# A change to a kernel

A Trainium2 kernel in raw Bass. Each change is traced through the code before it is run; then its result is given, and at the end why.

## The inputs

The reference program's inputs, by name, type and shape:

~~~text
x: float32 [64, 64, 1024]
itok_B_8_3872: int32 [64]
itok_B_0_7: int32 [64]
itok_B_0_2: int32 [64]
condB_codebook: float32 [64]
L0_cond_log_dt: float32 [64]
L0_cond_C: float32 [64, 64, 2]
L0_cond_log_A_real: float32 [64, 64]
L0_cond_A_imag: float32 [64, 64]
L0_cond_D: float32 [64]
L1_cond_W: float32 [1024, 1024]
L1_cond_Wr: float32 [8, 1024]
L1_cond_A: float32 [8, 16, 1024]
L1_cond_B: float32 [8, 1024, 16]
L2_cond_W: float32 [1024, 1024]
L2_cond_lora_A: float32 [5, 1024, 32]
L2_cond_lora_B_w: float32 [1024, 32]
L3_cond_weight: float32 [1024, 1024]
L3_cond_scale_log: float32 [1024, 8, 1]
L3_cond_lora_A: float32 [64, 1024]
L3_cond_lora_B: float32 [1024, 64]
~~~

## The kernel

This version passes the check below. Parts that the changes do not touch are left out, as marked.

~~~python
from contextlib import ExitStack
import math
import concourse.bass as bass
from concourse import mybir
F32 = mybir.dt.float32
F32R = mybir.dt.float32r
I32 = mybir.dt.int32
U32 = mybir.dt.uint32
ALU = mybir.AluOpType
ACT = mybir.ActivationFunctionType
AX_X = mybir.AxisListType.X
P = 128
BANK = 512
MAGIC = 12582912.0
LN2_HI, LN2_LO = 0.693145751953125, 1.42860682030941723e-6
TWO_PI = (6.28125, 0.0019350051879882812, 3.0199157663446e-07)
BIG = 3.0e38
def resid_stack_kernel(nc, x, lengths, languages, labels, codebook, log_dt, C_ri, log_A_real, A_imag, D_skip,
                       W1, Wr, A_lang, B_lang, W2, A_lab, B_lab, W3, scale_log, A3_lora, B3_lora, out):
    B, H, L = x.shape
    N = A_imag.shape[1]
    NC = L // P
    E, R, _ = A_lang.shape
    ER = E * R
    NL, _, RL = A_lab.shape
    LR = NL * RL
    R3 = A3_lora.shape[0]
    K_CODES = codebook.shape[0]
    HB = 2
    TILES = H // HB
    SPAN = 32
    LOWC = ER + E + LR
    C_H, C_LOG, C_LOW = L, L + ER, L + ER + E
    MW = L + LOWC
    EW = L + ER
    KP = P + L
    assert (B, N, ER, LR, HB * B, L // SPAN) == (64, 64, 128, 160, P, SPAN)
    MT = EW // P
    kpad = nc.dram_tensor("kpad", [H, 2, KP], F32, kind="Internal").ap()
    cursor = [(nc.sbuf_base + 31) // 32 * 32]
    def place(name, shape, dt, at=None):
        off = cursor[0] if at is None else at
        size = 4 * math.prod(shape[1:])
        t = nc.alloc_sbuf_tensor_at(name, shape, dt, offset=off)
        cursor[0] = off + (size + 31) // 32 * 32
        return t
    QUARTERS = 4
    QO = L // QUARTERS
    QT_TILES = QO // P
    QCOLS = QT_TILES * L
# ... lines 51 to 64 left out
    QT = place("QT", [P, NC, EW], F32)
    region_lowrank = cursor[0]
    LAp = place("LAp", [P, MT, LR], F32)
    AT = place("AT", [P, NC, ER + E], F32)
# ... lines 69 to 73 left out
    region_q = cursor[0]
    vq = place("vq", [P, QT_TILES, L], F32)
    dq = [place(f"dq{n}", [P, QT_TILES, L], F32) for n in range(2)]
    step_t = place("step_t", [P, 2, 1024], F32)
    qq = [place(f"quant{q}", [P, QT_TILES, L], F32) for q in range(QUARTERS)]
    tau = place("tau", [P, K_CODES + 1], F32)
    cb = place("cb", [P, K_CODES], F32)
# ... lines 81 to 85 left out
    half_pi = place("half_pi", [P, 1], F32)
    scale3 = place("scale3", [P, NC, NC], F32)
    inv_scale3 = place("inv_scale3", [P, NC, NC], F32)
    assert cursor[0] <= nc.sbuf_usable_end, cursor[0]
    E1 = place("E1", [P, NC, EW], F32, at=region_m)
    A2 = place("A2", [P, NC, L], F32)
    LA = place("LA", [P, NC, NL, RL], F32)
# ... lines 93 to 103 left out
    HH = H // 2
# ... lines 105 to 135 left out
    X = place("X", [P, L], F32, at=after_kernels)
    Xr = place("Xr", [P, NC, P], F32)
    toep = [place(f"toep{hh}", [P, 2, L], F32R) for hh in range(HB)]
    assert cursor[0] <= nc.sbuf_usable_end
    xT = place("xT", [P, NC, P], F32, at=region_carry)
    xrh = place("xrh", [P, NC, P], F32R)
    xrl = place("xrl", [P, NC, P], F32R)
    x0h = place("x0h", [P, NC, P], F32R)
    x0l = place("x0l", [P, NC, P], F32R)
    O = place("O", [P, L], F32)
    gsm = place("gsm", [P, 8, E], F32)
    gidx = place("gidx", [P, E], U32)
    hg = place("hg", [P, E, R], F32)
    hgTh = place("hgTh", [P, P], F32R)
    hgTl = place("hgTl", [P, P], F32R)
    lowm = place("lowm", [P, NL, RL], F32)
    low3 = place("low3", [P, 3, RL], F32)
    lowTs = place("lowTs", [3 * RL, P], F32R)
    assert cursor[0] <= after_kernels
    with ExitStack() as ctx:
        bank = [ctx.enter_context(nc.psum_tensor(f"bank{n}", [P, BANK], F32)) for n in range(8)]
        def sem(name):
            return ctx.enter_context(nc.semaphore(name))
        ld_kgen, ld_codes, ld_ids, ld_d = sem("ld_kgen"), sem("ld_codes"), sem("ld_ids"), sem("ld_d")
        ld_b3, ld_rank, ld_w1, ld_blang, ld_la = sem("ld_b3"), sem("ld_rank"), sem("ld_w1"), sem("ld_blang"), sem("ld_la")
        ld_w2, ld_w3 = [sem("ld_w2a"), sem("ld_w2b")], [sem(f"ld_w3_tile{t}") for t in range(QT_TILES)]
        kpad_stored = sem("kpad_stored")
        consts_ready, pool_step, bw_ready, e1_ready, a2_ready = (
            sem("consts_ready"), sem("pool_step"), sem("bw_ready"), sem("e1_ready"), sem("a2_ready"))
        dve_step, act_step, stage_full, stage_free = sem("dve_step"), sem("act_step"), sem("stage_full"), sem("stage_free")
        places_ready, sel_ready, early_done = sem("places_ready"), sem("sel_ready"), sem("early_done")
        nat_rem, nat_sin, nat4_ready = sem("nat_rem"), sem("nat_sin"), sem("nat4_ready")
        tab_rem, tab_sin, tab_ready = sem("tab_rem"), sem("tab_sin"), sem("tab_ready")
        kf_ready, kh_ready, kl_ready = sem("kf_ready"), sem("kh_ready"), sem("kl_ready")
        b3_hi, b3_lo = sem("b3_hi"), sem("b3_lo")
        quant_init, quant_done, v_used = sem("quant_init"), sem("quant_done"), sem("v_used")
        qt_full, qt_free, a3_ready = sem("qt_full"), sem("qt_free"), sem("a3_ready")
        m_full, m_taken, m_lo, lowrank_hi, lowrank_lo = sem("m_full"), sem("m_taken"), sem("m_lo"), sem("lowrank_hi"), sem("lowrank_lo")
        passed = {e: sem(f"waits_passed_{e}") for e in ("dve", "pool")}
        def hold(eng, name):
            eng.sem_inc(passed[name], 1)
        def deltas(q):
            return [("delta", q, n) for n in range(2 * QT_TILES)]
        TABLES_AT = [(1, 7), (2, 0), (2, 6), (2, 9)]
        KERNELS_AT = (QUARTERS - 1, 5)
        order = [("b3t", 0), ("b3t", 1), ("codesT",)] + deltas(0) + [("w2t", 0, 0), ("w2t", 0, 1)]
        between = {0: [("codes",)], 1: [("nat4",), ("at", 0), ("at", 1), ("wrt",)], 2: deltas(1), 5: deltas(2), NC - 1: deltas(3)}
        for kt in range(NC):
            if kt + 1 < NC:
                order += [("w2t", kt + 1, 0), ("w2t", kt + 1, 1)]
            order += [("qt", kt)] + between.get(kt, [])
        order += [("a3", 0, n) for n in range(4)] + [("lap", mt) for mt in range(MT)]
        for q in range(QUARTERS):
            for mt in range(MT + 1):
                if (q, mt) == KERNELS_AT:
                    order += [("kern", g) for g in range(4)]
                order += [("m", q, mt)]
                if q + 1 < QUARTERS and mt in (2, 4, 6, 8):
                    order += [("a3", q + 1, mt // 2 - 1)]
        jobs = [j for j in order if j[0] not in ("qt", "m")]
        jobno = {j: n for n, j in enumerate(jobs)}
        mno = {j: n for n, j in enumerate(j for j in order if j[0] == "m")}
        def stage(j):
            return bank[jobno[j] % 2]
        def m_parts(q, mt):
            cols = slice(q * QO, (q + 1) * QO)
            if mt == MT:
                return slice(0, 3 * RL), R2s[:, cols], None
            if mt == NC:
                return slice(0, P), R1h[:, cols], R1l[:, cols]
            return slice(0, P), Mh[:, mt, cols], Ml[:, mt, cols]
        x_loaded, xr_copied, out_stored = sem("x_loaded"), sem("xr_copied"), sem("out_stored")
        toep_loaded = [sem("toep0_loaded"), sem("toep1_loaded")]
        def load_x(i):
            for hh in range(HB):
                nc.sync.dma_start(X[hh * B:(hh + 1) * B, :],
                             bass.AP(x.tensor, (HB * i + hh) * L, [[H * L, B], [1, L]])).then_inc(x_loaded, 16)
        def load_toep(i, hh):
            src = bass.AP(kpad.tensor, (HB * i + hh) * 2 * KP + 1, [[1, P], [KP, 2], [1, L]])
            nc.sync.dma_start(toep[hh][:, :, :].bitcast(F32), src).then_inc(toep_loaded[hh], 16)
        def reverse(i):
            nc.gpsimd.wait_ge(x_loaded, 32 * i + 32)
            hold(nc.gpsimd, "pool")
            nc.gpsimd.tensor_copy(Xr[:, :, :], X[:, :].rearrange("p (c l) -> p c l", c=NC)[:, :, ::-1]).then_inc(xr_copied, 1)
        with nc.Block() as block:
            @block.sync
            def _(sp):
# ... lines 223 to 225 left out
                sp.dma_start(cb[:, :], bass.AP(codebook.tensor, 0, [[0, P], [1, K_CODES]])).then_inc(ld_codes, 16)
                sp.dma_start(scale3[:, :, :], scale_log.rearrange("(t p) g a -> p t (g a)", p=P)).then_inc(ld_codes, 16)
                sp.dma_start(logs[:, 0:1], log_dt.rearrange("(h a) -> h a", a=1)).then_inc(ld_kgen, 16)
                sp.dma_start(logs[:, 1:1 + N], log_A_real).then_inc(ld_kgen, 16)
# ... lines 230 to 233 left out
                def load_w2(ot):
                    sp.dma_start(W2s[:, ot % 2, :], W2[ot * P:(ot + 1) * P, :]).then_inc(ld_w2[ot % 2], 16)
                def load_w3(q, t):
                    sp.dma_start(vq[:, t, :], W3[q * QO + t * P:q * QO + (t + 1) * P, :]).then_inc(ld_w3[t], 16)
                load_w2(0)
                load_w2(1)
                for it in range(NC):
                    sp.dma_start(E1[:, it, L:EW].rearrange("p (e r) -> p e r", e=E),
                                 B_lang[:, it * P:(it + 1) * P, :].rearrange("e o r -> o e r")).then_inc(ld_blang, 16)
                for t in range(QT_TILES):
                    load_w3(0, t)
                sp.dma_start(len_i[:, :], bass.AP(lengths.tensor, 0, [[0, P], [1, B]])).then_inc(ld_ids, 16)
# ... lines 246 to 257 left out
                def next_w3(q):
                    for t in range(QT_TILES):
                        sp.wait_ge(v_used, QT_TILES * (q - 1) + t + 1)
                        load_w3(q, t)
                for ot in range(2, NC):
                    sp.wait_ge(stage_full, jobno[("w2t", ot - 2, 1)] + 1)
                    load_w2(ot)
                    if ot == 5:
                        next_w3(1)
                for q in range(2, QUARTERS):
                    next_w3(q)
                sp.wait_ge(tab_ready, 2)
                load_x(0)
                for part, t, ready in ((0, Kh, kh_ready), (1, Kl, kl_ready)):
                    sp.wait_ge(ready, 1)
                    sp.dma_start(bass.AP(kpad.tensor, part * KP + P, [[SPAN, SPAN], [2 * KP, H], [1, SPAN]]),
                                 t[:, :, :].bitcast(F32)).then_inc(kpad_stored, 16)
                sp.wait_ge(kpad_stored, 48)
                for hh in range(HB):
                    load_toep(0, hh)
            @block.gpsimd
            def _(pool):
                n_step = [0]
                def step(ins):
                    n_step[0] += 1
                    ins.then_inc(pool_step, 1)
                    pool.wait_ge(pool_step, n_step[0])
                step(pool.memset(ident[:, :], 0.0))
                pool.memset(half_pi[:, :], math.pi / 2)
                pool.memset(zpad[:, :, :], 0.0)
                for t, pattern, multiplier in ((mrow[:, :], [[1, SPAN]], 0), (iota[:, :], [[1, K_CODES]], 0),
                                               (lidx[:, :, :], [[P, NC], [0, B]], 1)):
                    pool.iota(t, pattern=pattern, base=0, channel_multiplier=multiplier, allow_small_or_imprecise_dtypes=True)
                pool.affine_select(out=ident[:, :], in_=ident[:, :], compare_op=ALU.not_equal, fill=1.0, base=0,
                                   pattern=[[-1, P]], channel_multiplier=1).then_inc(consts_ready, 1)
                pool.wait_ge(consts_ready, 1)
                def finish_quarter(q):
                    for t in range(QT_TILES):
                        pool.wait_ge(v_used, QT_TILES * q + t + 1)
                        rounded = qq[q][:, t, :].rearrange("p (g k) -> p g k", g=NC)
                        step(pool.tensor_tensor(rounded, rounded, scale3[:, q * QT_TILES + t, :].unsqueeze(2).broadcast_to([P, NC, P]), ALU.mult))
                    pool.tensor_tensor(qq[q][:, :, :], qq[q][:, :, :], dq[q % 2][:, :, :], ALU.add).then_inc(quant_done, 1)
                pool.wait_ge(ld_w1, 16 * NC)
                for it in range(NC):
                    d = E1[:, it, it * P:(it + 1) * P]
                    pool.tensor_tensor(d, d, ident[:, :], ALU.add).then_inc(e1_ready, 1)
                for it in range(NC):
                    pool.wait_ge(stage_free, jobno[("w2t", it, it // 4)] + 1)
                    d = A2[:, it, it * P:(it + 1) * P]
                    pool.tensor_tensor(d, d, ident[:, :], ALU.add).then_inc(a2_ready, 1)
                    if it == 0:
                        pool.wait_ge(ld_blang, 16 * NC)
                        pool.tensor_scalar(E1[:, :, L:EW], E1[:, :, L:EW], 2.0, None, ALU.mult).then_inc(e1_ready, 1)
                    if it == 1:
                        pool.wait_ge(ld_rank, 48)
                        for n in range(3):
                            pool.tensor_scalar(Bw3[:, :, n * RL:(n + 1) * RL], BwIn[:, :, :], 0.5, None, ALU.mult).then_inc(bw_ready, 1)
                    if it == NC - 3:
                        finish_quarter(0)
                finish_quarter(1)
                for j in order:
                    name, *which = j
                    if j == ("lap", MT - 1):
                        pool.wait_ge(lowrank_hi, 3)
                        pool.tensor_tensor(Ml[:, :, C_H:C_LOW], AT[:, :, :], Mh[:, :, C_H:C_LOW].bitcast(F32), ALU.subtract).then_inc(lowrank_lo, 1)
                        pool.tensor_tensor(Ml[:, :, C_LOW:MW], LAp[:, 0:NC, :], Mh[:, :, C_LOW:MW].bitcast(F32), ALU.subtract).then_inc(lowrank_lo, 1)
                        pool.tensor_tensor(BLl[:, :], LAp[:, NC, :], BLh[:, :].bitcast(F32), ALU.subtract).then_inc(lowrank_lo, 1)
                    elif name == "a3" and which[0] == which[1]:
                        q = which[0]
                        pool.wait_ge(stage_free, jobno[j] + 1)
                        for t in range(QT_TILES):
                            d = A3[q % 2][:, q * QT_TILES + t, t * P:(t + 1) * P]
                            pool.tensor_tensor(d, d, ident[:, :], ALU.add).then_inc(a3_ready, 1)
                    elif name == "m":
                        q, mt = which
                        n = mno[j]
                        pool.wait_ge(m_taken, n + 1)
                        rows, hi, lo = m_parts(q, mt)
                        if mt == MT:
                            rows = slice(2 * RL, 3 * RL)
                            lo = hi = hi[2 * RL:3 * RL, :]
                            pool.wait_ge(m_lo, n)
                            pool.wait_ge(a3_ready, QT_TILES * min(q + 2, QUARTERS))
                        pool.tensor_tensor(lo, m32[rows, n % 2, :], hi.bitcast(F32), ALU.subtract).then_inc(m_lo, 1)
                        if mt == MT:
                            pool.wait_ge(m_lo, n + 1)
                        if j == ("m", 0, 4):
                            finish_quarter(2)
                        if j == ("m", QUARTERS - 1, 6):
                            reverse(0)
            @block.tensor
            def _(pe):
                pe.wait_ge(consts_ready, 1)
                def several(j, count, one):
                    if jobno[j] >= 2:
                        pe.wait_ge(stage_free, jobno[j] - 1)
                    for n in range(count):
                        last = one(stage(j), n)
                    last.then_inc(stage_full, 1)
                def b3t(g):
                    if g == 0:
                        pe.wait_ge(ld_b3, 64)
                    several(("b3t", g), 4, lambda ps, n: pe.transpose(
                        ps[0:2 * R3, n * P:(n + 1) * P], B3n[:, 4 * g + n, :, :].rearrange("p n r -> p (n r)"), ident[:, :]))
                def delta(q, n):
                    t, half = n // 2, n % 2
                    if q == 0 and n == 0:
                        pe.wait_ge(b3_lo, 2)
                    o = (q * QT_TILES + t) * P
                    cols = slice(half * BANK, (half + 1) * BANK)
                    factors = ((B3s[:, o:o + P], A3hh[:, cols]), (B3s[0:R3, o:o + P], A3lo[:, cols]))
                    several(("delta", q, n), 2, lambda ps, m: pe.matmul(ps[:, :], *factors[m], start=(m == 0), stop=(m == 1)))
                def w2t(ot, half):
                    if half == 0:
                        pe.wait_ge(ld_w2[ot % 2], 16 * (ot // 2 + 1))
                    several(("w2t", ot, half), 4, lambda ps, n: pe.transpose(
                        ps[:, n * P:(n + 1) * P], W2s[:, ot % 2, (4 * half + n) * P:(4 * half + n + 1) * P], ident[:, :]))
                def codes_t():
                    pe.wait_ge(places_ready, 1)
                    src = (cbw[:, 3, :], tau[:, 0:K_CODES], cb[:, :])
                    several(("codesT",), 3, lambda ps, n: pe.transpose(ps[0:K_CODES, n * P:(n + 1) * P], src[n], ident[:, :]))
                def codes():
                    pe.wait_ge(sel_ready, 1)
                    several(("codes",), 2, lambda ps, n: pe.matmul(ps[:, n * K_CODES:(n + 1) * K_CODES], codesT[:, 1 + n, :], sel[:, :],
                                                                    start=True, stop=True))
                def nat4_t():
                    pe.wait_ge(nat4_ready, 1)
                    several(("nat4",), 4, lambda ps, n: pe.transpose(ps[:, n * H:(n + 1) * H], nat4[:, n, :], ident[0:H, 0:H]))
                def at(g):
                    if g == 0:
                        pe.wait_ge(ld_rank, 48)
                    several(("at", g), 4, lambda ps, n: pe.transpose(
                        ps[:, n * P:(n + 1) * P], A_nat[:, (4 * g + n) * P:(4 * g + n + 1) * P], ident[:, :]))
                def wrt():
                    several(("wrt",), NC, lambda ps, c: pe.transpose(ps[:, c * E:(c + 1) * E], Wr_nat[:, c * P:(c + 1) * P], ident[0:E, 0:E]))
                def qt(kt):
                    if kt == 0:
                        pe.wait_ge(e1_ready, NC)
                    pe.wait_ge(a2_ready, kt + 1)
                    pe.wait_ge(stage_free, jobno[("w2t", kt, 1)] + 1)
                    if kt >= 2:
                        pe.wait_ge(qt_free, kt - 1)
                    s = 2 + 3 * (kt % 2)
                    for n, (a, b) in enumerate(((0, BANK), (BANK, L), (L, EW))):
                        if kt == 0 and a == L:
                            pe.wait_ge(e1_ready, NC + 1)
                        for it in range(NC):
                            last = pe.matmul(bank[s + n][:, 0:b - a], A2[:, it, kt * P:(kt + 1) * P], E1[:, it, a:b],
                                             start=(it == 0), stop=(it == NC - 1))
                    last.then_inc(qt_full, 1)
                def lap(mt):
                    if mt == 0:
                        pe.wait_ge(ld_la, 16 * NC)
                    several(("lap", mt), NC, lambda ps, it: pe.matmul(
                        ps[:, 0:LR], E1[:, it, mt * P:(mt + 1) * P], LA[:, it, :, :].rearrange("p l r -> p (l r)"),
                        start=(it == 0), stop=(it == NC - 1)))
                def a3(q, n):
                    if n == 0:
                        pe.wait_ge(quant_done, q + 1)
                    several(("a3", q, n), 2 * QT_TILES, lambda ps, m: pe.transpose(
                        ps[:, m * P:(m + 1) * P], qq[q][:, m % QT_TILES, (2 * n + m // QT_TILES) * P:(2 * n + m // QT_TILES + 1) * P], ident[:, :]))
                def kern(g):
                    if g == 0:
                        pe.wait_ge(tab_ready, 2)
                    several(("kern", g), 16, lambda ps, n: pe.matmul(ps[0:SPAN, n * SPAN:(n + 1) * SPAN], Ut[:, 16 * g + n, :], Vt[:, 16 * g + n, :],
                                                                      start=True, stop=True))
                def m(q, mt):
                    n = mno[("m", q, mt)]
                    if mt == 0:
                        pe.wait_ge(stage_free, jobno[("a3", q, 3)] + 1)
                        pe.wait_ge(a3_ready, QT_TILES * (q + 1))
                        if q == 0:
                            pe.wait_ge(qt_free, NC)
                            pe.wait_ge(bw_ready, 3)
                    if n >= 6:
                        pe.wait_ge(m_taken, n - 5)
                    rows = 3 * RL if mt == MT else P
                    for kt in range(NC):
                        lhs = Bw3[:, kt, :] if mt == MT else QT[:, kt, mt * P:(mt + 1) * P]
                        last = pe.matmul(bank[2 + n % 6][0:rows, 0:QO], lhs, A3[q % 2][:, kt, :], start=(kt == 0), stop=(kt == NC - 1))
                    last.then_inc(m_full, 1)
                do = dict(b3t=b3t, delta=delta, w2t=w2t, codesT=codes_t, codes=codes, nat4=nat4_t, at=at, wrt=wrt, qt=qt, lap=lap,
                          a3=a3, kern=kern, m=m)
                for name, *which in order:
                    do[name](*which)
            @block.scalar
            def _(act):
                n_step = [0]
                def step(ins):
                    n_step[0] += 1
                    ins.then_inc(act_step, 1)
                    act.wait_ge(act_step, n_step[0])
                def take(j, out, in_, scale=1.0):
                    act.wait_ge(stage_full, jobno[j] + 1)
                    act.activation(out, in_, ACT.Copy, scale=scale).then_inc(stage_free, 1)
                def table(k):
                    act.wait_ge(tab_rem, k + 1)
                    rem, sine = ((rem_v, sin_v), (rem_u, sin_u))[k % 2]
                    step(act.activation(sine[:, :, :], rem[:, :, :], ACT.Sin, scale=0.5))
                    step(act.activation(rem[:, :, :], rem[:, :, :], ACT.Abs))
                    act.activation(rem[:, :, :], rem[:, :, :], ACT.Sin, bias=half_pi[:, 0:1], scale=-0.5)
                    if k % 2 == 0:
                        act.activation(mag_v[:, :, :], expo[:, :, :], ACT.Exp).then_inc(tab_sin, 1)
                    else:
                        act.activation(expo[:, :, :], expo[:, :, :], ACT.Exp, scale=float(SPAN)).then_inc(tab_sin, 1)
                def nat_sine():
                    act.wait_ge(nat_rem, 1)
                    act.wait_ge(consts_ready, 1)
                    step(act.activation(nat[:, 4, :], nat[:, 3, :], ACT.Sin, scale=0.5))
                    step(act.activation(nat[:, 5, :], nat[:, 3, :], ACT.Abs))
                    act.activation(nat[:, 6, :], nat[:, 5, :], ACT.Sin, bias=half_pi[0:H, 0:1], scale=-0.5).then_inc(nat_sin, 1)
                def init_quarter(q):
                    act.activation(qq[q][:, :, :].rearrange("p t k -> p (t k)"), cb[:, 0:1].to_broadcast([P, QCOLS]), ACT.Copy).then_inc(quant_init, 1)
                for j in order:
                    name, *which = j
                    if name == "b3t":
                        take(j, B3raw[:, which[0] * BANK:(which[0] + 1) * BANK], stage(j)[0:2 * R3, :], scale=0.5)
                        if which[0] == 1:
                            act.wait_ge(stage_free, jobno[j] + 1)
                            act.activation(B3s[:, :], B3raw[:, :], ACT.Copy).then_inc(b3_hi, 1)
                            act.wait_ge(ld_b3, 64)
                            act.activation(A3hh[:, :], A3raw[:, :], ACT.Copy).then_inc(b3_hi, 1)
                    elif name == "delta":
                        q, n = which
                        if n == 0 and q >= 2:
                            act.wait_ge(quant_done, q - 1)
                        take(j, dq[q % 2][:, n // 2, n % 2 * BANK:(n % 2 + 1) * BANK], stage(j)[:, :])
                    elif name == "w2t":
                        ot, half = which
                        take(j, A2[:, 4 * half:4 * half + 4, ot * P:(ot + 1) * P], stage(j)[:, :].rearrange("p (t k) -> p t k", t=4))
                        if j == ("w2t", 1, 1):
                            nat_sine()
                    elif name == "codesT":
                        take(j, codesT[:, :, :], stage(j)[0:K_CODES, 0:3 * P].rearrange("p (n k) -> p n k", n=3))
                        init_quarter(0)
                    elif name == "codes":
                        take(j, steps[:, :, :], stage(j)[:, 0:2 * K_CODES].rearrange("p (n k) -> p n k", n=2))
                    elif name == "nat4":
                        take(j, tabs[:, :, :], stage(j)[:, 0:4 * H].rearrange("p (q h) -> p q h", q=4))
                    elif name == "at":
                        g = which[0]
                        take(j, AT[:, 4 * g:4 * g + 4, 0:ER], stage(j)[:, :].rearrange("p (c e) -> p c e", c=4))
                    elif name == "wrt":
                        take(j, AT[:, :, ER:ER + E], stage(j)[:, 0:NC * E].rearrange("p (c e) -> p c e", c=NC))
                    elif name == "qt":
                        kt = which[0]
                        if kt == 2:
                            act.wait_ge(bw_ready, 3)
                            act.wait_ge(kpad_stored, 16)
                            act.wait_ge(early_done, 1)
                        s = 2 + 3 * (kt % 2)
                        act.wait_ge(qt_full, kt + 1)
                        act.activation(QT[:, kt, 0:BANK], bank[s][:, :], ACT.Copy)
                        act.activation(QT[:, kt, BANK:L], bank[s + 1][:, :], ACT.Copy)
                        act.activation(QT[:, kt, L:EW], bank[s + 2][:, 0:ER], ACT.Copy).then_inc(qt_free, 1)
                        if 0 < kt < QUARTERS:
                            init_quarter(kt)
                    elif name == "lap":
                        mt = which[0]
                        take(j, LAp[:, mt, :], stage(j)[:, 0:LR])
                        if mt == MT - 1:
                            act.wait_ge(stage_free, jobno[j] + 1)
                            act.activation(Mh[:, :, C_H:C_LOW], AT[:, :, :], ACT.Copy).then_inc(lowrank_hi, 1)
                            act.activation(Mh[:, :, C_LOW:MW], LAp[:, 0:NC, :], ACT.Copy).then_inc(lowrank_hi, 1)
                            act.activation(BLh[:, :], LAp[:, NC, :], ACT.Copy).then_inc(lowrank_hi, 1)
                    elif name == "a3":
                        q, n = which
                        take(j, A3[q % 2][:, 2 * n:2 * n + 2, :], stage(j)[:, :].rearrange("p (t o) -> p t o", t=2))
                    elif name == "kern":
                        g = which[0]
                        take(j, Kf[:, 16 * g:16 * g + 16, :], stage(j)[0:SPAN, :].rearrange("a (h b) -> a h b", h=16))
                        if g == 3:
                            act.wait_ge(kf_ready, 1)
                            act.activation(Kh[:, :, :], Kf[:, :, :], ACT.Copy).then_inc(kh_ready, 1)
                    else:
                        q, mt = which
                        n = mno[j]
                        rows, hi, _ = m_parts(q, mt)
                        act.wait_ge(m_full, n + 1)
                        act.activation(hi, bank[2 + n % 6][rows, 0:QO], ACT.Copy)
                        if n == 0:
                            act.wait_ge(lowrank_lo, 3)
                        if n >= 2:
                            act.wait_ge(m_lo, n - 1)
                        act.activation(m32[rows, n % 2, :], bank[2 + n % 6][rows, 0:QO], ACT.Copy).then_inc(m_taken, 1)
                        if (q, mt) in TABLES_AT:
                            table(TABLES_AT.index((q, mt)))
            @block.vector
            def _(dve):
                n_step = [0]
                def step(ins):
                    n_step[0] += 1
                    ins.then_inc(dve_step, 1)
                    dve.wait_ge(dve_step, n_step[0])
                def exp_to(dst, src, rows, w):
                    t = [ex[0:rows, n, 0:w] for n in range(6)]
                    bits = ex_bits[0:rows, 0:w]
                    step(dve.tensor_scalar(t[0], src, -87.0, 88.0, ALU.max, ALU.min))
                    step(dve.tensor_scalar(t[1], t[0], 1.0 / math.log(2.0), MAGIC, ALU.mult, ALU.add))
                    step(dve.tensor_scalar(t[2], t[1], MAGIC, None, ALU.subtract))
                    step(dve.scalar_tensor_tensor(t[3], t[2], -LN2_HI, t[0], ALU.mult, ALU.add))
                    step(dve.scalar_tensor_tensor(t[4], t[2], -LN2_LO, t[3], ALU.mult, ALU.add))
                    step(dve.tensor_scalar(t[5], t[4], 1.0 / math.factorial(7), None, ALU.mult))
                    for n in range(6, 0, -1):
                        step(dve.scalar_tensor_tensor(t[5], t[5], 1.0 / math.factorial(n), t[4], ALU.add, ALU.mult))
                    step(dve.tensor_scalar(t[5], t[5], 1.0, None, ALU.add))
                    step(dve.tensor_scalar(bits, t[2], 127.0, float(1 << 23), ALU.add, ALU.mult))
                    step(dve.tensor_tensor(dst, t[5], bits.bitcast(F32), ALU.mult))
                def reduce_angle(dst, ang, tmp):
                    step(dve.tensor_scalar(tmp, ang, 1.0 / (2 * math.pi), MAGIC, ALU.mult, ALU.add))
                    step(dve.tensor_scalar(tmp, tmp, MAGIC, None, ALU.subtract))
                    step(dve.scalar_tensor_tensor(dst, tmp, -TWO_PI[0], ang, ALU.mult, ALU.add))
                    step(dve.scalar_tensor_tensor(dst, tmp, -TWO_PI[1], dst, ALU.mult, ALU.add))
                    return dve.scalar_tensor_tensor(dst, tmp, -TWO_PI[2], dst, ALU.mult, ALU.add)
                dve.wait_ge(ld_codes, 32)
                w0, w1, w2, places = (cbw[:, k, :] for k in range(4))
                step(dve.scalar_tensor_tensor(w0, cb[:, :], -1.0, cb[:, :], ALU.mult, ALU.max))
                step(dve.reduce_max(cbs[:, 1:2], w0, AX_X))
                step(dve.tensor_scalar(cbs[:, 0:1], cbs[:, 1:2], 1e-8, None, ALU.max))
# ... lines 577 to 600 left out
                for n, (lo_part, raw, hi_part) in enumerate(((B3s[R3:2 * R3, :], B3raw[R3:2 * R3, :], B3s[R3:2 * R3, :]),
                                                             (A3lo[:, :], A3raw[0:R3, :], A3hh[0:R3, :]))):
                    dve.wait_ge(b3_hi, n + 1)
                    dve.tensor_tensor(lo_part, raw, hi_part.bitcast(F32), ALU.subtract).then_inc(b3_lo, 1)
                flat = scale3[:, :, :].rearrange("p t g -> p (t g)")
                exp_to(flat, flat, P, NC * NC)
                step(dve.reciprocal(inv_scale3[:, :, :], scale3[:, :, :]))
                dve.wait_ge(ld_kgen, 64)
                exp_to(exps[:, :], logs[:, :], H, 1 + N)
# ... lines 610 to 645 left out
                for s in range(2):
                    cols = slice(s * N, (s + 1) * N)
                    step(dve.scalar_tensor_tensor(nat4[:, 3, cols], t0, 2.0, t2, ALU.mult, ALU.mult))
                    step(dve.tensor_copy(nat4[:, 0, cols], dtA_re))
                    last = dve.tensor_copy(nat4[:, 1, cols], dtA_im)
                    if s == 0:
                        step(last)
                last.then_inc(nat4_ready, 1)
                dve.wait_ge(ld_ids, 80)
                step(dve.tensor_copy(len_f[:, :], len_i[:, :]))
                step(dve.tensor_tensor(mask[:, :, :], lidx[:, :, :], len_f[:, :].unsqueeze(1).broadcast_to([P, NC, B]), ALU.is_lt))
                step(dve.tensor_copy(ids_f[:, :], ids_i[:, :]))
                step(dve.tensor_scalar(langbias[:, :], iota[:, 0:E], ids_f[:, 0:1], 5.0, ALU.is_equal, ALU.mult))
# ... lines 659 to 667 left out
                CH = step_t.shape[2]
                n_ch = QCOLS // CH
                BITS = K_CODES.bit_length() - 1
                assert K_CODES == 1 << BITS
                def rise_from(k, at, vf, qf, first):
                    k = nc.s_assert_within(k, 0, K_CODES - 1, skip_runtime_bounds_check_because="k is below n_kept")
                    assert n_ch == 2
                    for c in range(n_ch):
                        if not first:
                            dve.wait_ge(dve_step, at - 1 + c)
                        dve.tensor_scalar(step_t[:, c, :], vf[:, c * CH:(c + 1) * CH], kept_tau[:, bass.ds(k, 1)], rise[:, bass.ds(k, 1)],
                                          ALU.is_gt, ALU.mult).then_inc(dve_step, 1)
                    for c in range(n_ch):
                        cols = slice(c * CH, (c + 1) * CH)
                        dve.wait_ge(dve_step, at + c + 1)
                        dve.tensor_tensor(qf[:, cols], qf[:, cols], step_t[:, c, :], ALU.add).then_inc(dve_step, 1)
                per = 2 * n_ch
                groups = QT_TILES * NC
                for q in range(QUARTERS):
                    tiles = slice(q * QT_TILES, (q + 1) * QT_TILES)
                    vf, df, qf = (t[:, :, :].rearrange("p t k -> p (t k)") for t in (vq, dq[q % 2], qq[q]))
                    vg, qg = (t[:, :, :].rearrange("p t (g k) -> p (t g) k", g=NC) for t in (vq, qq[q]))
                    inv_g, scale_g = (t[:, tiles, :].rearrange("p t g -> p (t g)").unsqueeze(2).broadcast_to([P, groups, P])
                                      for t in (inv_scale3, scale3))
                    dve.wait_ge(stage_free, jobno[("delta", q, 2 * QT_TILES - 1)] + 1)
                    for t in range(QT_TILES):
                        dve.wait_ge(ld_w3[t], 16 * (q + 1))
                        step(dve.tensor_tensor(vq[:, t, :], vq[:, t, :], dq[q % 2][:, t, :], ALU.add))
                    step(dve.tensor_tensor(vg, vg, inv_g, ALU.mult))
                    dve.wait_ge(quant_init, q + 1)
                    base = n_step[0]
                    done = base
# ... lines 700 to 715 left out
                    n_step[0] = base + per * (K_CODES - 1)
                    for t in range(QT_TILES):
                        step(dve.tensor_tensor(qq[q][:, t, :], qq[q][:, t, :], vq[:, t, :], ALU.subtract))
                        dve.tensor_tensor(qq[q][:, t, :], qq[q][:, t, :], vq[:, t, :], ALU.add).then_inc(v_used, 1)
                    if q == QUARTERS - 1:
                        dve.wait_ge(v_used, QT_TILES * QUARTERS)
                        step(dve.tensor_tensor(qg, qg, scale_g, ALU.mult))
                        dve.wait_ge(quant_done, QUARTERS - 1)
                        dve.tensor_tensor(qf, qf, df, ALU.add).then_inc(quant_done, 1)
                dve.wait_ge(quant_done, QUARTERS)
                dve.wait_ge(stage_full, jobno[("a3", 1, 3)] + 1)
                tb = [P, HH, SPAN]
                lo, hi = slice(0, N), slice(N, 2 * N)
                for half in range(2):
                    rows = slice(half * HH, (half + 1) * HH)
                    q = [tabs[:, k, rows].unsqueeze(2).broadcast_to(tb) for k in range(4)]
                    m = mrow[:, :].unsqueeze(1).broadcast_to(tb)
                    step(dve.tensor_tensor(theta[:, :, :], q[1], m, ALU.mult))
                    step(dve.tensor_tensor(expo[:, :, :], q[0], m, ALU.mult))
# ... lines 735 to 759 left out
                dve.tensor_tensor(Kl[:, :, :], Kf[:, :, :], Kh[:, :, :].bitcast(F32), ALU.subtract).then_inc(kl_ready, 1)
        xrev_ready, xrh_done, xrl_done = sem("xrev_ready"), sem("xrh_done"), sem("xrl_done")
        xnat_ready, xT_done = sem("xnat_ready"), sem("xT_done")
        conv_done, x0_done, x0h_done, x0l_done = sem("conv_done"), sem("x0_done"), sem("x0h_done"), sem("x0l_done")
# ... lines 764 to 769 left out
        LAST = TILES - 1
        with nc.Block() as block:
            @block.sync
            def _(sp):
                def store(i):
                    for hh in range(HB):
                        sp.dma_start(bass.AP(out.tensor, (HB * i + hh) * L, [[H * L, B], [1, L]]),
                                     O[hh * B:(hh + 1) * B, :]).then_inc(out_stored, 16)
                def tile(i, more):
                    if more:
                        sp.wait_ge(xnat_ready, HB * i + 2 * HB)
                        load_x(i + 2)
                        for hh in range(HB):
                            sp.wait_ge(conv_done, HB * i + HB + hh + 1)
                            load_toep(i + 2, hh)
                    sp.wait_ge(out_taken, 2 * i + 3)
                    store(i)
# ... lines 787 to 797 left out
            def _(pool):
                with pool.Fori(1, TILES) as i:
                    pool.wait_ge(xrev_ready, HB * i)
                    hold(pool, "pool")
                    reverse(i)
            @block.tensor
            def _(pe):
                def reversed_in(i, first=False):
                    pe.wait_ge(xr_copied, i + 1)
                    if not first:
                        pe.wait_ge(xT_done, HB * i)
                    for c in range(NC):
                        last = pe.transpose(psX[c // 4][:, c % 4 * P:(c % 4 + 1) * P], Xr[:, c, :], ident[:, :])
                        if c % 4 == 3:
                            last.then_inc(xrev_ready, 1)
                def natural_in(i):
                    for g in range(2):
                        pe.wait_ge(xrl_done, 2 * i + g + 1)
                        for c in range(4 * g, 4 * g + 4):
                            last = pe.transpose(psX[g][:, c % 4 * P:(c % 4 + 1) * P], X[:, c * P:(c + 1) * P], ident[:, :])
                        last.then_inc(xnat_ready, 1)
                def conv(i, hh):
                    pe.wait_ge(toep_loaded[hh], 16 * i + 16)
                    for d in range(NC):
                        cols = slice(d * P, (d + 1) * P)
                        for n, (part, xr) in enumerate(((0, xrh), (0, xrl), (1, xrh))):
                            last = pe.matmul(psY[hh][:, d * B:NC * B].rearrange("p (c b) -> p c b", b=B), toep[hh][:, part, cols],
                                             xr[:, 0:NC - d, hh * B:(hh + 1) * B],
                                             start=(d == 0 and n == 0), stop=(d == NC - 1 and n == 2))
                    last.then_inc(conv_done, 1)
                def low_in(i):
                    pe.wait_ge(x0l_done, HB * i + HB)
                    for c in range(NC):
                        for n, (xs, ms) in enumerate(((x0h, Mh), (x0h, Ml), (x0l, Mh))):
                            last = pe.matmul(psL[:, 0:LOWC], xs[:, c, :], ms[:, c, L:MW], start=(c == 0 and n == 0), stop=False,
                                             skip_group_check=True)
                    last.then_inc(lr_done, 1)
                def main(i):
                    pe.wait_ge(out_taken, 2 * i + 1)
                    for c in range(NC):
                        for n, (xs, ms) in enumerate(((x0h, Mh), (x0h, Ml), (x0l, Mh))):
                            for nh in range(2):
                                pe.matmul(psO[nh][:, :], xs[:, c, :], ms[:, c, nh * BANK:(nh + 1) * BANK],
                                          start=(c == 0 and n == 0), stop=False)
                def gated_transpose(i):
                    pe.wait_ge(hg_done, i + 1)
                    pe.transpose(psT[:, 0:P], hg[:, :, :].rearrange("p e r -> p (e r)"), ident[:, :]).then_inc(hgT_ready, 1)
                def low_gated(i):
                    pe.wait_ge(hgTl_done, i + 1)
                    for n, (a, b) in enumerate(((hgTh, BLh), (hgTh, BLl), (hgTl, BLh))):
                        last = pe.matmul(psL[:, ER + E:LOWC], a[:, :], b[:, :], start=False, stop=(n == 2), skip_group_check=True)
                    last.then_inc(low_done, 1)
                def low_transpose(i):
                    pe.wait_ge(low3_done, i + 1)
                    pe.transpose(psT[0:3 * RL, P:2 * P], low3[:, :, :].rearrange("p n r -> p (n r)"), ident[:, :]).then_inc(lowT_ready, 1)
                def gated_out(i):
                    for a, b in ((hgTh, R1h), (hgTh, R1l), (hgTl, R1h)):
                        for nh in range(2):
                            pe.matmul(psO[nh][:, :], a[:, :], b[:, nh * BANK:(nh + 1) * BANK], start=False, stop=False)
                def low_out(i):
                    pe.wait_ge(lowTl_done, i + 1)
                    for nh in range(2):
                        last = pe.matmul(psO[nh][:, :], lowTs[:, :], R2s[:, nh * BANK:(nh + 1) * BANK], start=False, stop=True)
                    last.then_inc(out_full, 1)
                def tile(i, more):
                    if more:
# ... lines 864 to 885 left out
            def _(act):
                def reversed_hi(i):
                    for g in range(2):
                        act.wait_ge(xrev_ready, 2 * i + g + 1)
                        act.activation(xrh[:, 4 * g:4 * g + 4, :].rearrange("p c b -> p (c b)"), psX[g][:, :], ACT.Copy).then_inc(xrh_done, 1)
                def natural(i):
                    for g in range(2):
                        act.wait_ge(xnat_ready, 2 * i + g + 1)
                        act.activation(xT[:, 4 * g:4 * g + 4, :].rearrange("p c b -> p (c b)"), psX[g][:, :], ACT.Copy).then_inc(xT_done, 1)
                def x0_hi(i, hh):
                    act.wait_ge(x0_done, HB * i + hh + 1)
                    cols = slice(hh * B, (hh + 1) * B)
                    act.activation(x0h[:, :, cols], xT[:, :, cols], ACT.Copy).then_inc(x0h_done, 1)
                def gate_exp(i):
                    act.wait_ge(gap_done, i + 1)
                    act.activation(gsm[:, 3, 0:1], gsm[:, 2, 0:1], ACT.Exp).then_inc(gexp_done, 1)
                def gated_hi(i):
                    act.wait_ge(hgT_ready, i + 1)
                    act.activation(hgTh[:, :], psT[:, 0:P], ACT.Copy).then_inc(hgTh_done, 1)
                def low_hi(i):
                    act.wait_ge(lowT_ready, i + 1)
                    act.activation(lowTs[:, :], psT[0:3 * RL, P:2 * P], ACT.Copy).then_inc(lowTh_done, 1)
                def take_out(i, first=False):
                    act.wait_ge(out_full, i + 1)
                    if not first:
                        act.wait_ge(out_stored, 32 * i)
                    for nh in range(2):
                        act.activation(O[:, nh * BANK:(nh + 1) * BANK], psO[nh][:, :], ACT.Copy).then_inc(out_taken, 1)
                def tile(i, more, first=False):
                    if more:
# ... lines 916 to 936 left out
            def _(dve):
                def reversed_lo(i):
                    for g in range(2):
                        dve.wait_ge(xrh_done, 2 * i + g + 1)
                        t = [v[:, 4 * g:4 * g + 4, :].rearrange("p c b -> p (c b)") for v in (xrl, xrh)]
                        dve.tensor_tensor(t[0], psX[g][:, :], t[1].bitcast(F32), ALU.subtract).then_inc(xrl_done, 1)
                def select(i, hh):
                    dve.wait_ge(xT_done, 2 * i + 2)
                    dve.wait_ge(conv_done, HB * i + hh + 1)
                    hold(dve, "dve")
                    dve.copy_predicated(xT[:, :, hh * B:(hh + 1) * B], mask[:, :, :],
                                        psY[hh][:, :].rearrange("p (c b) -> p c b", b=B)).then_inc(x0_done, 1)
                def x0_lo(i, hh):
                    dve.wait_ge(x0h_done, HB * i + hh + 1)
                    cols = slice(hh * B, (hh + 1) * B)
                    dve.tensor_tensor(x0l[:, :, cols], xT[:, :, cols], x0h[:, :, cols].bitcast(F32), ALU.subtract).then_inc(x0l_done, 1)
                GATE_STEPS = 10
                def gate(i):
                    done = [0]
                    def step(ins):
                        done[0] += 1
                        ins.then_inc(gate_step, 1)
                        dve.wait_ge(gate_step, GATE_STEPS * i + done[0])
# ... lines 960 to 976 left out
                    dve.tensor_tensor(hg[:, :, :], psL[:, 0:ER].rearrange("p (e r) -> p e r", e=E),
                                      g.unsqueeze(2).broadcast_to([P, E, R]), ALU.mult).then_inc(hg_done, 1)
                def gated_lo(i):
                    dve.wait_ge(hgTh_done, i + 1)
                    dve.tensor_tensor(hgTl[:, :], psT[:, 0:P], hgTh[:, :].bitcast(F32), ALU.subtract).then_inc(hgTl_done, 1)
                def low_select(i):
                    dve.wait_ge(low_done, i + 1)
                    dve.tensor_tensor(lowm[:, :, :], psL[:, ER + E:LOWC].rearrange("p (l r) -> p l r", l=NL),
                                      labsel[:, :].unsqueeze(2).broadcast_to([P, NL, RL]), ALU.mult).then_inc(gate_low, 1)
                    dve.wait_ge(gate_low, 2 * i + 1)
                    dve.tensor_reduce(low3[:, 0, :], lowm[:, :, :].rearrange("p l r -> p r l"), AX_X, ALU.add).then_inc(gate_low, 1)
                    dve.wait_ge(gate_low, 2 * i + 2)
                    dve.tensor_copy(low3[:, 1:3, :], low3[:, 0:1, :].broadcast_to([P, 2, RL])).then_inc(low3_done, 1)
                def low_lo(i):
                    dve.wait_ge(lowTh_done, i + 1)
                    part = lowTs[RL:2 * RL, :]
                    dve.tensor_tensor(part, psT[RL:2 * RL, P:2 * P], part.bitcast(F32), ALU.subtract).then_inc(lowTl_done, 1)
# ... lines 994 to 1014 left out
_INS = ["x", "itok_B_8_3872", "itok_B_0_7", "itok_B_0_2", "condB_codebook", "L0_cond_log_dt", "L0_cond_C",
# ... lines 1016 to 1018 left out
def kernel(**inputs):
# ... lines 1020 to 1024 left out
    for name in _INS:
        a = np.ascontiguousarray(inputs[name])
        arrays[f"in_{name}"] = a
        args.append(nc.dram_tensor(f"in_{name}", a.shape, mybir.dt.from_np(a.dtype), kind="ExternalInput").ap())
    shape = inputs["x"].shape
    args.append(nc.dram_tensor("out_x", shape, F32, kind="ExternalOutput").ap())
# ... lines 1031 to 1034 left out
~~~

## The check

Each version is built for the chip and then run in the instruction-level simulator with its race detector on. The run must end, and the outputs must be finite and agree with the reference within bounds. A version can fail by a data race, a semaphore race, a deadlock, NaN or inf, wrong values, a read of memory that it has not written, or a refusal by the build. The simulator fills memory that was never written with NaN and refuses most reads of bytes that still belong to an earlier tile.

## Change 1, to the kernel above

~~~diff
--- before.py
+++ after.py
@@ -168,7 +168,7 @@
         tab_rem, tab_sin, tab_ready = sem("tab_rem"), sem("tab_sin"), sem("tab_ready")
         kf_ready, kh_ready, kl_ready = sem("kf_ready"), sem("kh_ready"), sem("kl_ready")
         b3_hi, b3_lo = sem("b3_hi"), sem("b3_lo")
-        quant_init, quant_done, v_used = sem("quant_init"), sem("quant_done"), sem("v_used")
+        quant_init, quant_done, v_used, rescaled = sem("quant_init"), sem("quant_done"), sem("v_used"), sem("rescaled")
         qt_full, qt_free, a3_ready = sem("qt_full"), sem("qt_free"), sem("a3_ready")
         m_full, m_taken, m_lo, lowrank_hi, lowrank_lo = sem("m_full"), sem("m_taken"), sem("m_lo"), sem("lowrank_hi"), sem("lowrank_lo")
         passed = {e: sem(f"waits_passed_{e}") for e in ("dve", "pool")}
@@ -292,10 +292,7 @@
                                    pattern=[[-1, P]], channel_multiplier=1).then_inc(consts_ready, 1)
                 pool.wait_ge(consts_ready, 1)
                 def finish_quarter(q):
-                    for t in range(QT_TILES):
-                        pool.wait_ge(v_used, QT_TILES * q + t + 1)
-                        rounded = qq[q][:, t, :].rearrange("p (g k) -> p g k", g=NC)
-                        step(pool.tensor_tensor(rounded, rounded, scale3[:, q * QT_TILES + t, :].unsqueeze(2).broadcast_to([P, NC, P]), ALU.mult))
+                    pool.wait_ge(rescaled, QT_TILES * (q + 1))
                     pool.tensor_tensor(qq[q][:, :, :], qq[q][:, :, :], dq[q % 2][:, :, :], ALU.add).then_inc(quant_done, 1)
                 pool.wait_ge(ld_w1, 16 * NC)
                 for it in range(NC):
@@ -466,6 +463,13 @@
                     step(act.activation(nat[:, 4, :], nat[:, 3, :], ACT.Sin, scale=0.5))
                     step(act.activation(nat[:, 5, :], nat[:, 3, :], ACT.Abs))
                     act.activation(nat[:, 6, :], nat[:, 5, :], ACT.Sin, bias=half_pi[0:H, 0:1], scale=-0.5).then_inc(nat_sin, 1)
+                def rescale_quarter(q):
+                    for t in range(QT_TILES):
+                        act.wait_ge(v_used, QT_TILES * q + t + 1)
+                        for g in range(NC):
+                            group = qq[q][:, t, g * P:(g + 1) * P]
+                            last = act.activation(group, group, ACT.Copy, scale=scale3[:, q * QT_TILES + t, g:g + 1])
+                        last.then_inc(rescaled, 1)
                 def init_quarter(q):
                     act.activation(qq[q][:, :, :].rearrange("p t k -> p (t k)"), cb[:, 0:1].to_broadcast([P, QCOLS]), ACT.Copy).then_inc(quant_init, 1)
                 for j in order:
@@ -505,6 +509,8 @@
                             act.wait_ge(bw_ready, 3)
                             act.wait_ge(kpad_stored, 16)
                             act.wait_ge(early_done, 1)
+                        if kt == 5:
+                            rescale_quarter(0)
                         s = 2 + 3 * (kt % 2)
                         act.wait_ge(qt_full, kt + 1)
                         act.activation(QT[:, kt, 0:BANK], bank[s][:, :], ACT.Copy)
@@ -512,6 +518,8 @@
                         act.activation(QT[:, kt, L:EW], bank[s + 2][:, 0:ER], ACT.Copy).then_inc(qt_free, 1)
                         if 0 < kt < QUARTERS:
                             init_quarter(kt)
+                        if kt == NC - 1:
+                            rescale_quarter(1)
                     elif name == "lap":
                         mt = which[0]
                         take(j, LAp[:, mt, :], stage(j)[:, 0:LR])
@@ -540,6 +548,8 @@
                         if n >= 2:
                             act.wait_ge(m_lo, n - 1)
                         act.activation(m32[rows, n % 2, :], bank[2 + n % 6][rows, 0:QO], ACT.Copy).then_inc(m_taken, 1)
+                        if (q, mt) == (0, 4):
+                            rescale_quarter(2)
                         if (q, mt) in TABLES_AT:
                             table(TABLES_AT.index((q, mt)))
             @block.vector
~~~

### Trace

1. Hunks in order.
   - Semaphore line: adds `rescaled`.
   - `finish_quarter`: drops the `v_used` waits and two stepped Pool multiplies by `scale3`; adds `pool.wait_ge(rescaled, QT_TILES * (q + 1))`. It still adds `dq[q % 2]` into `qq[q]` and increments `quant_done`.
   - New `rescale_quarter` on the scalar engine: waits `v_used`, runs `NC` in-place Copy activations per tile on `qq[q]` with a `[P,1]` scale from `scale3`, and increments `rescaled`.
   - Calls: `rescale_quarter(0)` before the `qt_full` wait of `kt == 5`, `(1)` at the end of `kt == NC - 1`, `(2)` after `m_taken` of `(0, 4)`.

2. Sizes. `L // SPAN == SPAN` gives L = 1024, so NC = 8, QO = 256, QT_TILES = 2 and QCOLS = 2048. Each quarter gives 2 increments of `rescaled`, from 16 activations. Pool waits for 2, 4 and 6, and ACT produces 2, 4 and 6 by quarters 0, 1 and 2. Quarter 3 stays on DVE (`if q == QUARTERS - 1`), and no Pool call waits for 8. Only ACT increments `rescaled`, always in the same order, so no other increment can meet a wait. The counts agree.

3. Is the new operand legal? `scale=scale3[:, q * QT_TILES + t, g:g + 1]` is a `[128, 1]` fp32 SBUF operand; the Trainium skill's ScalarE page allows scale as an immediate or a per-partition pointer. Input and output are `[128, 128]` fp32 in SBUF, with the same start and steps. The bias stays at the default, as in `take`. The activation-table page says Copy gets its own operand handling, but names no ban on a pointer scale. A builder refusal of this pairing would be an unseen rule, so it remains only a small risk.

4. Values. The removed multiply broadcast `scale3[:, q*2+t, g]` over the 128 columns of group g. The new slice `g * P:(g + 1) * P` uses the same scale. For q = 2, t = 1, g = 7 the columns are 896..1023 and the scale row is 5, within `[P, 8, 8]`. The affine is one fp32 fused multiply-add with bias zero, so a single rounding remains. The quarter's `dq` is added afterwards, as before. Values agree.

5. Who writes `qq` and `scale3` before ACT reads them? DVE subtracts `vq` under `step`, then adds `vq` with `.then_inc(v_used, 1)`. Tile t of quarter q raises `v_used` to 2q + t + 1, exactly what ACT waits for. `scale3` is finished by `exp_to`, whose instructions are stepped, before the quarter loop; the following reciprocal reading it is stepped too. Thus the `v_used` wait also orders `scale3`. `qq[q]` was filled by `init_quarter`, and DVE waits `quant_init` before using it. These reads are covered.

6. Is one increment after eight activations enough? The eight groups are disjoint, so none reads another's output. Issue order is not by itself completion, but the PSUM page calls the ScalarE queue strict FIFO and says engine-attached updates fire on completion. The activation carrying the increment is the last of eight on one engine; the visible `qt` evacuation uses three activations with the same kind of single increment, and PE reads all three parts. In-order completion closes this for Pool's add.

7. What went away with the Pool waits? Pool's add used to learn through `v_used` that DVE had finished reading `dq` and writing `qq`. Now ACT waits on `v_used` and then raises `rescaled`, so the knowledge passes through. The `dq` data comes from ACT's own `take` of the deltas: quarter 0 early, quarter 1 after `qt` 2, quarter 2 after `qt` 5. Each precedes its `rescale_quarter` on ACT. `pool_step` loses the stepped multiplies, but `n_step` is counted by the same helper, so the remaining step value is consistent. Removing the Pool-to-Pool dependency also leaves no unsynchronised Pool read.

8. Can `dq` be overwritten too early? `delta` 2 writes `dq[0]` after `act.wait_ge(quant_done, 1)`, and `delta` 3 writes `dq[1]` after `quant_done` 2. Those follow Pool's adds of quarters 0 and 1. The DVE reads of the same buffers came before `v_used`, which ACT itself has passed. Both reuses remain ordered.

9. First deadlock question: ACT at `kt == 5`. It waits for `v_used` 1 and 2. DVE's quarter 0 needs W3's first load, which SP starts without a wait, and delta 0, `quant_init` 1 and the codes, these three before `qt` 5 in `order`. Pool has already emitted `a2_ready` 6 before entering `finish_quarter(0)`, since that call follows the diagonal add of `it == 5`, whose stage `("w2t", 5, 1)` ACT took earlier. ACT then raises `rescaled` to 2, Pool makes `quant_done` 1, and only afterwards does ACT reach delta 2's wait for it. Further evidence: SP runs `next_w3(1)` after `load_w2(5)`, so `load_w2(6)` already follows `v_used` 2, and `("w2t", 6, ...)` precedes `qt` 5 on ACT. The wait is met.

10. Second: `kt == 7`. PE's `qt(7)` needs `a2_ready` 8; Pool gets there after `finish_quarter(0)`, which step 9 released. ACT evacuates it, raises `qt_free`, then waits `v_used` 3 and 4. DVE quarter 1 needs delta 1, `quant_init` 2 (raised after `qt` 1) and W3 reloaded after `v_used` 1 and 2. All are behind ACT. `rescaled` 4 then frees Pool's `finish_quarter(1)`, before ACT asks for `quant_done` 2 at delta 3. No cycle.

11. Third: `m(0, 4)`, n = 4. ACT raises `m_taken` to 5 before waiting for `v_used` 5 and 6. Pool waits `m_taken` 5, subtracts, raises `m_lo` to 5, and waits `rescaled` 6. DVE quarter 2 needs delta 2, `quant_init` 3 and W3 reloaded after `v_used` 3 and 4, none later than ACT's position. SP reaches `next_w3(2)` after its W2 loads, whose `stage_full` waits are also behind. DVE waits for `stage_full` of `("a3", 1, 3)` and for tables only after all quarters. In quarter 3 DVE waits `quant_done` 3, which Pool gives after `rescaled` 6. PE may stall on a bank or stage until ACT resumes, but DVE does not wait on that PE work. This wait also resolves. `TABLES_AT` begins at (1, 7), so no table work is displaced.

12. Lifetimes. A3 transposes of `qq[q]` wait for `quant_done`, hence for ACT's scaling. DVE's visible table writes come after `quant_done` 4. `scale3` is still read by DVE in quarter 3, later than ACT's last use, and `load_x(0)` waits for `tab_ready`, after ACT's tables. One semaphore is added, with no SBUF growth.

13. Left out in part: the DVE lines around the quantiser loop, `gate`, the engines' `tile` bodies and `kernel`. The verdict does not rest on them.

14. No fault follows from the printed lines. The riskiest new access is ACT's in-place rewrite of `qq[q]` between DVE's rounding and Pool's add. It is closed in front by `act.wait_ge(v_used, QT_TILES * q + t + 1)` and behind by `pool.wait_ge(rescaled, QT_TILES * (q + 1))`. The three placements each precede the first ACT wait that needs their result. The forecast is a pass, with residual doubt on the pointer scale with Copy and the omitted DVE lines.

Verdict before the run: it passes the check (chance of passing: 88 in 100).

### Result

The version passed the check. It also gave the right result on a Trainium2 chip.

## Why change 1 passed

A near version deadlocked:

~~~text
DeadlockException: Deadlock detected!
simulate(): machine quiescent with 25 timeline(s) still parked — deadlock:
  core 0 I-1498: parked on SemWait { wait: SyncWait { sync_type: semaphore, id: 138, ant_name: Some("quant_done"), wait_mode: sem_ge_imm, wait_value: Some(1), wait_reg: None }, receive_overhead_ns: 4 }
  core 0 I-220: parked on SemWait { wait: SyncWait { sync_type: semaphore, id: 139, ant_name: Some("v_used"), wait_mode: sem_ge_imm, wait_value: Some(5), wait_reg: None }, receive_overhead_ns: 0 }
[cut]
~~~

From that version to this one:

~~~diff
--- before.py
+++ after.py
@@ -510,4 +510,6 @@
                             act.wait_ge(kpad_stored, 16)
                             act.wait_ge(early_done, 1)
+                        if kt == 5:
+                            rescale_quarter(0)
                         s = 2 + 3 * (kt % 2)
                         act.wait_ge(qt_full, kt + 1)
@@ -517,4 +519,6 @@
                         if 0 < kt < QUARTERS:
                             init_quarter(kt)
+                        if kt == NC - 1:
+                            rescale_quarter(1)
                     elif name == "lap":
                         mt = which[0]
@@ -527,6 +531,4 @@
                     elif name == "a3":
                         q, n = which
-                        if n == 0 and q < QUARTERS - 1:
-                            rescale_quarter(q)
                         take(j, A3[q % 2][:, 2 * n:2 * n + 2, :], stage(j)[:, :].rearrange("p (t o) -> p t o", t=2))
                     elif name == "kern":
@@ -547,4 +549,6 @@
                             act.wait_ge(m_lo, n - 1)
                         act.activation(m32[rows, n % 2, :], bank[2 + n % 6][rows, 0:QO], ACT.Copy).then_inc(m_taken, 1)
+                        if (q, mt) == (0, 4):
+                            rescale_quarter(2)
                         if (q, mt) in TABLES_AT:
                             table(TABLES_AT.index((q, mt)))
~~~

The riskiest point is where ACT pauses to rescale, because ACT later waits for the result of its own rescale. Before delta 2, after `qt` 5, ACT runs `act.wait_ge(quant_done, q - 1)`, a wait for 1. Only Pool's `finish_quarter(0)` gives that, after `rescaled` 2. Here `if kt == 5: rescale_quarter(0)` comes earlier on ACT.

In the near version the call stood at the `a3` job with n == 0, after every `qt` and delta. ACT parked on `quant_done` 1 and could never raise `rescaled`. The message's I-1498 waits for exactly that. The engine is not named, but only ACT fits: PE's `("a3", 0, 0)` waits for the same value but lies behind delta jobs whose banks ACT does not free. I-220, `v_used` 5, is SP's `next_w3(3)` (2 × 2 + 0 + 1): quarter 2 cannot be rounded without delta 2.

The other two moves matter likewise (not run separately). Delta 3 needs `quant_done` 2, so quarter 1 is rescaled at `kt == NC - 1`. Pool stops in `finish_quarter(2)` with `m_lo` at 5, and ACT at n = 7 needs 6, so quarter 2 is rescaled at (0, 4).

The rule comes from the code: an engine's wait must not depend on its own later instruction. The chip run also gave the right result.

The trace in hindsight. The forecast was right. Steps 9 to 11 decided it, with step 8 supplying the `quant_done` waits that the near version met.

Step 9 is false in one phrase: "only afterwards does ACT reach delta 2's wait". ACT may reach that wait before Pool's add and block there; what must come first on ACT is the raise of `rescaled` to 2, and it does.

The other counts hold when recounted: 16 activations per quarter, `rescaled` 2, 4, 6, `a2_ready` 6 before `finish_quarter(0)`, `m_taken` 5.

The result settles the doubt of step 3 about a pointer scale with Copy: the build accepted it and the values were right. Step 12 is false in one clause: no wait puts DVE's quarter 3 read of `scale3` after ACT's last use, since DVE reads it before its wait for `quant_done` 3; this is harmless, because both only read it. Step 13 admits the left-out quantiser lines. Step 6's completion order is an inference from the strict FIFO.

To carry over. When work moves from one engine to another inside a hand-synchronised pipeline, list every later wait of the receiving engine that depends on that work, and check that the moved work stands before the first of them in that engine's program order.
